# A change to a kernel

A Trainium2 kernel in raw Bass. Each change is traced through the code before it is run; then its result is given, and at the end why.

## The inputs

From the reference program:

~~~python
kernel_name = 'mk_early_fusion_d4_tok_img1024_r4_90a0c4'
~~~

The reference program's inputs, by name, type and shape:

~~~text
x: float32 [8, 256, 256, 1]
txt: float32 [8, 77, 256]
L0_tok_Wa: float32 [1024, 1]
L0_tok_ba: float32 [1]
L0_tok_Wd1: float32 [3072, 3]
L0_tok_bd1: float32 [3]
L0_tok_Wd2: float32 [12288, 3]
L0_tok_bd2: float32 [3]
L0_tok_Wd3: float32 [49152, 3]
L0_tok_bd3: float32 [3]
L0_attn_ln_g: float32 [256]
L0_attn_ln_b: float32 [256]
L0_attn_Wq: float32 [256, 256]
L0_attn_bq: float32 [256]
L0_attn_Wk: float32 [256, 256]
L0_attn_bk: float32 [256]
L0_attn_Wv: float32 [256, 256]
L0_attn_bv: float32 [256]
L0_ffn_wf: float32 [256, 256]
L0_ffn_uf: float32 [256, 256]
L0_ffn_bf: float32 [256]
L0_ffn_wi: float32 [256, 256]
L0_ffn_ui: float32 [256, 256]
L0_ffn_bi: float32 [256]
L0_ffn_wc: float32 [256, 256]
L0_ffn_uc: float32 [256, 256]
L0_ffn_bc: float32 [256]
L0_ffn_wo: float32 [256, 256]
L0_ffn_uo: float32 [256, 256]
L0_ffn_bo: float32 [256]
L0_ffn_in_c: float32 [256]
L1_attn_w_qkva: float32 [768, 256]
L1_attn_gamma: float32 [256]
L1_ffn_qweights: int32 [6, 256, 256]
L1_ffn_scales: float32 [6, 256, 16]
L1_ffn_biases: float32 [6, 256]
L1_ffn_lora_a: float32 [6, 32, 256]
L1_ffn_lora_b: float32 [6, 256, 32]
L1_ffn_ln_gamma: float32 [3, 256]
L1_ffn_ln_beta: float32 [3, 256]
L2_attn_Wq: float32 [256, 256]
L2_attn_bq: float32 [256]
L2_attn_Wk: float32 [256, 256]
L2_attn_bk: float32 [256]
L2_attn_Wv: float32 [256, 256]
L2_attn_bv: float32 [256]
L2_ffn_Wr: float32 [256, 8]
L2_ffn_br: float32 [8]
L2_ffn_W1: float32 [8, 256, 1024]
L2_ffn_W2: float32 [8, 1024, 256]
L3_attn_Wq: float32 [128, 1024]
L3_attn_Wk: float32 [128, 256]
L3_attn_Wv: float32 [128, 256]
L3_attn_Wo: float32 [1024, 256]
L3_attn_q_phase_angle: float32 [16]
L3_attn_alibi_log_slopes: float32 [16]
L3_ffn_W_sw: float32 [256, 8]
L3_ffn_b_sw: float32 [8]
L3_ffn_W1: float32 [8, 256, 1024]
L3_ffn_b1: float32 [8, 1024]
L3_ffn_W2: float32 [8, 1024, 256]
L3_ffn_b2: float32 [8, 256]
~~~

## The kernel

This version passes the check below. Parts that the changes do not touch are left out, as marked.

~~~python
from contextlib import ExitStack
import concourse.bass as bass
from concourse import mybir
F32 = mybir.dt.float32
F32R = mybir.dt.float32r
BF16 = mybir.dt.bfloat16
I32 = mybir.dt.int32
U32 = mybir.dt.uint32
ALU = mybir.AluOpType
ACT = mybir.ActivationFunctionType
AX = mybir.AxisListType
B = 8
T = 333
TT = 111
# ... lines 15 to 21 left out
E = 8
# ... lines 23 to 30 left out
class Shared:
    def __init__(self, nc, ctx, ins):
        sb = lambda name, shape, dt=F32: ctx.enter_context(nc.sbuf_tensor(name, shape, dt))
# ... lines 34 to 42 left out
    def early(self, ctx):
        sb = lambda name, shape: ctx.enter_context(self.nc.sbuf_tensor(name, shape, F32))
# ... lines 45 to 60 left out
def batch_stats(nc, vector, sh, b, src=None, dst=None):
# ... lines 62 to 71 left out
def tokenise(nc, sh, ins, h0):
    RB = 16
    n1, n2, n3 = 8 * 128, 4 * 64, 2 * 32
    with ExitStack() as ctx:
        sb = lambda name, shape, dt=F32: ctx.enter_context(nc.sbuf_tensor(name, shape, dt))
        sem = lambda name: ctx.enter_context(nc.semaphore(name))
# ... lines 78 to 95 left out
        img_in, wa_in, txt_out = (sem(n) for n in ("img_in", "wa_in", "txt_out"))
        h0_out, h_in = ([sem(f"{n}{i}") for i in range(2)] for n in ("h0_out", "h_in"))
        wd_in = [sem(f"wd_in{i}") for i in range(3)]
        dots_done, summed, z_ready, exp_done, image_ready, group_ready = (
            sem(n) for n in ("dots_done", "summed", "z_ready", "exp_done", "image_ready", "group_ready"))
        const_ready = sem("const_ready")
        block = ctx.enter_context(nc.Block())
        @block.sync
        def _(sync):
            sync.dma_start(img[:, :, :], ins["x"].rearrange("(p r) c -> p r c", r=RB)).then_inc(img_in, 16)
            for lv in (2, 1, 0):
                for b in range(B):
                    sync.dma_start(wd[lv][16 * b:16 * b + 16, :, :], ins[f"wd{lv}"]).then_inc(wd_in[lv], 16)
            sync.dma_start(h0[:, IMG:T, :], ins["txt"]).then_inc(txt_out, 16)
            sync.wait_ge(image_ready, 1)
            for b in range(B):
                sync.dma_start(h0[b, 0:IMG, :].rearrange("(p r) c -> p r c", r=RB),
                               out[16 * b:16 * b + 16, :, :]).then_inc(h0_out[b // (B // 2)], 16)
            sync.wait_ge(txt_out, 16)
            for half in range(2):
                sync.wait_ge(h0_out[half], 16 * (B // 2))
                a = half * (B // 2)
                sync.dma_start(sh.h[:, NT * a:NT * (a + B // 2), :],
                               h0[a:a + B // 2].rearrange("b (t p) c -> p (b t) c", p=TT)).then_inc(h_in[half], 16)
            sync.wait_ge(sh.weights_in, 48)
        @block.gpsimd
        def _(pool):
            nc.gpsimd.memset(sh.ident[:, :], 0.0)
            nc.gpsimd.memset(group[:, :], 1.0)
            nc.gpsimd.memset(sh.eps[:, :], EPS)
            nc.gpsimd.memset(sh.mhalf[:, :], -0.5)
            pool.drain()
            nc.gpsimd.affine_select(out=sh.ident[:, :], in_=sh.ident[:, :], compare_op=ALU.not_equal, fill=1.0,
                                    base=0, pattern=[[-1, 128]], channel_multiplier=1)
            g3 = group[:, :].rearrange("p (g r) -> p g r", r=16)
            nc.gpsimd.affine_select(out=g3, in_=g3, compare_op=ALU.is_ge, fill=0.0,
                                    base=0, pattern=[[-16, 8], [0, 16]], channel_multiplier=1)
            pool.drain()
            nc.gpsimd.affine_select(out=g3, in_=g3, compare_op=ALU.is_ge, fill=0.0,
                                    base=15, pattern=[[16, 8], [0, 16]],
                                    channel_multiplier=-1).then_inc(group_ready, 1)
        @block.scalar
        def _(act):
            act.dma_start(wa[:, :], ins["wa"]).then_inc(wa_in, 16)
            act.dma_start(gb[:, :], ins["gb"].partition_broadcast(128)).then_inc(wa_in, 16)
            act.dma_start(sh.cols[:, :, :], ins["cols"]).then_inc(sh.weights_in, 16)
            act.dma_start(sh.rows[:, :, :], ins["rows"].partition_broadcast(TT)).then_inc(sh.weights_in, 16)
            act.dma_start(sh.w[:, :, :, :], ins["w"]).then_inc(sh.weights_in, 16)
            act.wait_ge(z_ready, 1)
            nc.scalar.activation(ez[:, 0:1], z[:, 0:1], ACT.Exp, scale=-1.0)
            nc.scalar.activation(ez[:, 1:10], z[:, 1:10], ACT.Exp).then_inc(exp_done, 1)
        @block.tensor
        def _(pe):
            pe.wait_ge(group_ready, 1)
            pe.wait_ge(dots_done, 1)
            nc.tensor.matmul(ps[:, 0:10], group[:, :], dots[:, :], start=True, stop=True).then_inc(summed, 1)
        @block.vector
        def _(dve):
# ... lines 154 to 194 left out
            dve.wait_ge(exp_done, 1)
# ... lines 196 to 236 left out
def token_scale(nc, pool, sh, tmp, kind, done):
# ... lines 238 to 245 left out
        return
    g.tensor_tensor(r, a, mh, ALU.pow)
    pool.drain()
    g.tensor_tensor(b, r, r, ALU.mult)
    pool.drain()
    g.tensor_tensor(b, b, var, ALU.mult)
    pool.drain()
    if kind == "twice":
        g.tensor_tensor(b, b, eps, ALU.add)
        pool.drain()
    else:
        g.tensor_scalar(b, b, 1e-24 / D, None, ALU.max)
        pool.drain()
# ... lines 259 to 265 stand in the diff
    TE = T + 1
    HIGH = -4096
    AHEAD = 9
    with ExitStack() as ctx:
        sb = lambda name, shape, dt=F32: ctx.enter_context(nc.sbuf_tensor(name, shape, dt))
        pb = lambda name: ctx.enter_context(nc.psum_tensor(name, [128, 512], F32))
        pb2 = lambda name: ctx.enter_context(nc.psum_tensor(name, [128, 2, 512], F32))
        sem = lambda name: ctx.enter_context(nc.semaphore(name))
        halves = nc.dram_tensor("halves_scratch", [4, 2, 128, TE], F32, kind="Internal").ap()
        xn = sb("xn", [TT, NT, D])
        xT = sb("xT", [128, KT, T])
        raw = [sb(f"raw{i}", [128, T]) for i in range(2)]
        high = [sb(f"high{i}", [128, TE]) for i in range(4)]
        low = [sb(f"low{i}", [128, TE]) for i in range(4)]
        mhigh = sb("mhigh", [128, T])
        qs = [sb(f"qs{i}", [128, NPAIR, TE], F32R) for i in range(2)]
        ks = [sb(f"ks{i}", [128, NPAIR, TE], F32R) for i in range(2)]
        vS = [sb(f"vS{i}", [TT, NT, H, 32]) for i in range(2)]
        mx = [sb(f"mx{i}", [TT, NT, 128]) for i in range(2)]
        mT = [sb(f"mT{i}", [128, TE], F32R) for i in range(2)]
        spread = sb("spread", [128, 2, TT], F32R)
        sign = sb("sign", [128, 2])
        less = sb("less", [128, 1])
        PT = [sb(f"PT{i}", [TT, 2, NT, T]) for i in range(2)]
        oS = sb("oS", [128, T])
        rec = sb("rec", [TT, NT, 4])
# ... lines 292 to 305 stand in the diff
        qt = lambda a: slice(a * TT, (a + 1) * TT)
        START = [("x", 0), ("x", 1), ("qk", 0), ("qk", 1), ("qk", 2), ("qk", 3), ("v", 0), ("v", 1), ("most", 0)]
        N0 = len(START)
        AT = [(1, "x", 0), (2, "x", 1), (3, "qk", 0), (4, "qk", 1), (5, "most", 1), (6, "ot", 3), (7, "qk", 2),
              (8, "qk", 3), (9, "ot", 0), (11, "most", 2), (12, "v", 0), (13, "v", 1), (15, "ot", 1), (17, "most", 3),
              (21, "ot", 2), (23, "most", 0)]
        before = lambda kind, j: (kind, j) == ("ot", 3)
        own = lambda kind, j: kind == "ot" and j < 3 or kind == "most" and j > 0
        def begin(b):
            return N0 if isinstance(b, int) and b == 0 else 16 * b + N0 - 1
        def listed(first, last):
            return [(at, kind, j) for at, kind, j in AT
                    if not (first and before(kind, j)) and not (last and not (own(kind, j) or before(kind, j)))]
# ... lines 319 to 339 left out
        def _(sync):
# ... lines 341 to 348 left out
                for s in range(2):
                    for g, half in enumerate((0, 1, 0, 1) if n % 2 == 0 else (0, 0, 1, 1)):
                        at = 64 * s + 16 * g
                        sync.dma_start(dst[at:at + 16, J:J + 4, :].bitcast(F32),
                                       halves[n, half].rearrange("(j s d) e -> s d j e", j=4, s=2)[s]
                                       ).then_inc(stack_in[n], 16)
            def batch(b, p):
                for n in (0, 2):
                    write(b, n)
                    write(b, n + 1)
                    if n == 0 and some(b - 1):
                        sync.wait_ge(st_done, NS * (b - 1))
                    stack(b, p, n)
# ... lines 362 to 381 stand in the diff
            token_scale(nc, pool, sh, ps_tmp, "twice", scaled)
            for i in range(4):
                g.memset(high[i][:, T:TE], 0.0)
                r = g.memset(low[i][:, T:TE], 0.0)
            r.then_inc(zero_cols, 1)
            for i in range(2):
                g.memset(mT[i][:, :].bitcast(I32), 0)
                g.memset(mx[i][:, :, :], 0.0)
            for p in range(2):
                g.memset(vS[p][:, :, :, DH:32], 0.0)
            pool.drain()
# ... lines 393 to 399 stand in the diff
                g.tensor_tensor(low[n][:, 0:T], raw[n % 2][:, :], high[n][:, 0:T], ALU.subtract).then_inc(low_ready, 1)
            for n in range(4):
                lower(0, n)
            def body(b, p, first, last):
                for n in range(4):
                    if not last:
                        lower(b + 1, n)
            batches(pool, body)
        @block.vector
        def _(dve):
            v = nc.vector
            dve.wait_ge(scaled, 1)
            def norm(b):
# ... lines 413 to 426 left out
            def piece(kind, j, b, p, n):
                if kind == "qk":
                    dve.wait_ge(piece_out, n + 1)
# ... lines 430 to 435 left out
                dve.wait_ge(piece_done, n + 1)
                if kind == "v":
# ... lines 438 to 441 left out
                    r.then_inc(piece_out, 1)
                if kind == "most":
                    v.tensor_scalar(mhigh[:, :].bitcast(I32), psM[:, 0:T].bitcast(I32), HIGH, None, ALU.bitwise_and)
                    dve.drain()
                    v.scalar_tensor_tensor(mT[j % 2][:, 0:T], psM[:, 0:T], less[:, 0:1], mhigh[:, :], ALU.mult,
                                           ALU.add).then_inc(piece_out, 1)
                if kind == "ot":
# ... lines 449 to 454 left out
                    r.then_inc(piece_out, 1)
# ... lines 456 to 491 left out
        def _(act):
            s_ = nc.scalar
            def piece(kind, j, b, p, n):
                if kind == "x":
                    act.wait_ge(piece_done, n + 1)
                    s_.activation(xT[:, j, :], psM[:, 0:T], ACT.Identity, bias=sh.col("a_b", j),
                                  scale=sh.col("a_g", j)).then_inc(piece_out, 1)
                if kind == "qk":
                    act.wait_ge(piece_done, n + 1)
# ... lines 501 to 503 left out
                    s_.activation(raw[j % 2][:, :], psM[:, 0:T], ACT.Identity, bias=bias,
                                  scale=scale).then_inc(piece_out, 1)
            def exp(b, s):
                jp, a = s // NT, s % NT
                act.wait_ge(st_done, NS * b + s + 1)
                if a == 0 and some(NPAIR * b + jp - 1):
                    act.wait_ge(pv_done, NPAIR * b + jp - 1)
                s_.activation(PT[jp % 2][:, :, a, :], psT[0:TT, :, 0:T], ACT.Exp).then_inc(exp_done, 1)
            def out(b, g):
                act.wait_ge(pv_done, NPAIR * b + 2 * g + 2)
                s_.activation(oS[:, :], psO[:, 0:T], ACT.Copy).then_inc(o_out, 1)
# ... lines 515 to 530 left out
        def _(pe):
            mm = nc.tensor.matmul
            def piece(kind, j, b, p, n):
                if some(n):
                    pe.wait_ge(piece_out, n)
# ... lines 536 to 555 left out
                if kind == "ot":
                    pe.wait_ge(o_out, 4 * b + j + 1)
                    for t in range(NT):
                        r = nc.tensor.transpose(psM[0:TT, 128 * t:128 * t + 128], oS[:, qt(t)], sh.ident[:, :])
                r.then_inc(piece_done, 1)
# ... lines 561 to 571 left out
            def scores_less_most(b, p, s, first, last):
                jp, a = s // NT, s % NT
                if s % 6 == 0:
                    pe.wait_ge(piece_out, most_place(b, jp // 2, first, last) + 1)
                if some(NS * b + s):
                    pe.wait_ge(exp_done, NS * b + s)
# ... lines 578 to 584 left out
            def values(b, p, s):
                jp, a = s // NT, s % NT
                pe.wait_ge(exp_done, NS * b + s + 1)
                if s % 6 == 0 and some(4 * b + jp // 2):
                    pe.wait_ge(o_out, 4 * b + jp // 2)
# ... lines 590 to 594 left out
                if a == NT - 1:
                    r.then_inc(pv_done, 1)
# ... lines 597 to 603 left out
            def body(b, p, first, last):
                for s in range(NS):
                    if s + AHEAD < NS or not last:
                        scores(*of(b, p, s + AHEAD))
                    if s >= 2:
                        values(b, p, s - 2)
                    elif not first:
                        values(b - 1, 1 - p, NS + s - 2)
                    for args in pieces(b, p, s, first, last):
                        piece(*args)
                    scores_less_most(b, p, s, first, last)
                if last:
                    values(b, p, NS - 2)
# ... lines 617 to 623 stand in the diff
        sem = lambda name: ctx.enter_context(nc.semaphore(name))
        xn = sb("r_xn", [TT, NT, D])
        xT = sb("r_xT", [128, B, KT, T])
        c = sb("r_c", [128, KT, T])
        gates = [sb(f"r_g{i}", [128, KT, T]) for i in range(3)]
# ... lines 629 to 634 stand in the diff
             "scaled", "xn_ready", "t_done", "xT_ready", "gate_done", "act_done", "c_ready", "cu_done", "cu_out",
             "y_done", "y_added", "y_out", "back_done", "h_added"))
        block = ctx.enter_context(nc.Block())
        qt = lambda a: slice(a * TT, (a + 1) * TT)
        GATES = (("f_wf", "f_uf", "f_bf"), ("f_wi", "f_ui", "f_bi"), ("f_wc", "f_uc", "f_bc"))
# ... lines 640 to 645 stand in the diff
            v.memset(c[:, :, :], 0.0)
            dve.drain()
            for k in range(KT):
                r = v.tensor_scalar(c[:, k, :], c[:, k, :], sh.col("f_c0", k), None, ALU.add)
            r.then_inc(c_ready, 1)
            dve.wait_ge(scaled, 1)
            def norm(b):
                for t in range(NT):
                    r = v.tensor_scalar(xn[:, t, :], sh.h[:, 3 * b + t, :], sh.mv[:, 3 * b + t, 0:1],
                                        sh.rs[:, bass.ds(3 * b + t, 1)], ALU.subtract, ALU.mult)
                r.then_inc(xn_ready, 1)
            norm(0)
            def step(b, p, has_next):
# ... lines 659 to 771 left out
def scan_layer(nc, sh, quant):
    with ExitStack() as ctx:
        sb = lambda name, shape, dt=F32: ctx.enter_context(nc.sbuf_tensor(name, shape, dt))
        pb = lambda name: ctx.enter_context(nc.psum_tensor(name, [128, 512], F32))
        sem = lambda name: ctx.enter_context(nc.semaphore(name))
# ... lines 777 to 785 left out
        scaled, xn_ready, t_done, xT_ready, a_done, a_out, k_done, q_done, y_ready, back_done, h_added = (
            sem("s_" + n) for n in ("scaled", "xn_ready", "t_done", "xT_ready", "a_done", "a_out", "k_done",
                                    "q_done", "y_ready", "back_done", "h_added"))
        block = ctx.enter_context(nc.Block())
        qt = lambda a: slice(a * TT, (a + 1) * TT)
        @block.sync
        def _(sync):
            quant.load(sync)
        @block.gpsimd
        def _(pool):
            token_scale(nc, pool, sh, ps_tmp, "rms", scaled)
# ... lines 797 to 828 left out
        def _(act):
            s = nc.scalar
            def turn_out(b, p):
                for k in range(KT):
                    act.wait_ge(t_done, 2 * b + k + 1)
                    s.activation(xT[p][:, k, :], psT[k][:, 0:T], ACT.Identity, scale=sh.col("s_g", k)).then_inc(xT_ready, 1)
            turn_out(0, 0)
            def body(b, p, has_next):
                if has_next:
                    turn_out(b + 1, 1 - p)
                for m in range(KT):
                    act.wait_ge(a_done, 2 * b + m + 1)
                    act.wait_ge(y_ready, 2 * b)
                    s.activation(decay[:, m, :], psA[m][:, 0:T], ACT.Sigmoid).then_inc(a_out, 1)
            both(act, body)
# ... lines 844 to 880 left out
class Quantised:
    def __init__(self, nc, ctx, ins):
        R, self.ins = 32, ins
        sb = lambda name, shape, dt=F32: ctx.enter_context(nc.sbuf_tensor(name, shape, dt))
# ... lines 885 to 897 left out
def quantised(nc, sh, pre):
    with ExitStack() as ctx:
        sb = lambda name, shape, dt=F32: ctx.enter_context(nc.sbuf_tensor(name, shape, dt))
        pb = lambda name: ctx.enter_context(nc.psum_tensor(name, [128, 512], F32))
        sem = lambda name: ctx.enter_context(nc.semaphore(name))
# ... lines 903 to 912 left out
        scaled, lora_done, w_ready, x_ready, t_done, xT_ready, y_done, y_out, stats_ready, y_scaled, g_ready, begun, copied = (
            sem("q_" + n) for n in ("scaled", "lora_done", "w_ready", "x_ready", "t_done", "xT_ready",
                                    "y_done", "y_out", "stats_ready", "y_scaled", "g_ready", "begun", "copied"))
        block = ctx.enter_context(nc.Block())
# ... lines 917 to 919 left out
        def _(pool):
            token_scale(nc, pool, sh, ps_tmp, "plain", scaled)
            gp = nc.gpsimd
            for j in range(3):
                def stage(b, p, j=j):
                    pool.wait_ge(g_ready, B * j + b + 1)
                    pool.wait_ge(t_done, B * 2 * j + b - 1 if j > 0 or not isinstance(b, int) else 0)
                    pool.sem_inc(begun, 1)
# ... lines 928 to 932 left out
                def body(b, p, j=j):
# ... lines 934 to 936 left out
                    pool.sem_inc(begun, 1)
# ... lines 938 to 996 left out
        def _(act):
            s = nc.scalar
            for n in range(PASSES):
                def turn_out(b, p, n=n):
                    act.wait_ge(t_done, B * n + b + 1)
                    for k in range(KT):
                        src = psT[p][k][:, 0:T]
                        if n % 2 == 0:
                            r = s.activation(xT[p][:, k, :], src, ACT.Copy)
                        else:
                            r = s.activation(xT[p][:, k, :], src, ACT.Gelu, bias=sh.col(f"q_b{n // 2}", k),
                                             scale=sh.col(f"q_g{n // 2}", k))
                    r.then_inc(xT_ready, 1)
                both(act, lambda b, p, has_next: turn_out(b, p))
# ... lines 1011 to 1043 left out
def masked_attention(nc, sh, ins, experts):
    NP = 9
    LOWEST = -3.4028234663852886e38
    with ExitStack() as ctx:
        sb = lambda name, shape, dt=F32: ctx.enter_context(nc.sbuf_tensor(name, shape, dt))
        pb = lambda name: ctx.enter_context(nc.psum_tensor(name, [128, 512], F32))
        sem = lambda name: ctx.enter_context(nc.semaphore(name))
# ... lines 1051 to 1067 left out
        (scaled, consts, xn_ready, piece_done, piece_out, v_done, v_out, s_done, max_done, exp_done, t_done, pt_done,
         pv_done, h_added, row_begun) = (sem("m_" + n) for n in (
             "scaled", "consts", "xn_ready", "piece_done", "piece_out", "v_done", "v_out", "s_done", "max_done",
             "exp_done", "t_done", "pt_done", "pv_done", "h_added", "row_begun"))
        block = ctx.enter_context(nc.Block())
        qt = lambda a: slice(a * TT, (a + 1) * TT)
        @block.sync
        def _(sync):
            experts.load(sync, ins["moe1"], range(3, E))
        @block.gpsimd
        def _(pool):
            token_scale(nc, pool, sh, ps_tmp, "plain", scaled)
            nc.gpsimd.memset(mask[:, :], 0.0)
            pool.drain()
            nc.gpsimd.affine_select(out=mask[:, :], in_=mask[:, :], compare_op=ALU.not_equal, fill=LOWEST,
                                    base=2 * TT, pattern=[[-1, 5 * TT]], channel_multiplier=1).then_inc(consts, 1)
        @block.vector
        def _(dve):
# ... lines 1086 to 1100 left out
            def body(b, p, has_next):
                def row_max(u):
                    i = (p + u) % 2
                    dve.wait_ge(s_done, NT * b + u + 1)
                    dve.wait_ge(exp_done, NT * b + (u - 1 if u >= 1 else 0))
# ... lines 1106 to 1111 left out
                def turned(u):
                    i = (p + u) % 2
                    dve.wait_ge(t_done, NT * b + u + 1)
                    dve.wait_ge(pv_done, NT * b + (u - 1 if u >= 1 else 0))
                    v.tensor_copy(PT[i][:, :, :], psP[i][0:TT, 0:T].rearrange("k (a q) -> k a q", a=NT)).then_inc(pt_done, 1)
                def combine(u):
# ... lines 1118 to 1120 left out
                    dve.wait_ge(pv_done, NT * b + u + 1)
# ... lines 1122 to 1124 left out
                if has_next:
                    dve.wait_ge(piece_done, 6 * b + 2)
# ... lines 1127 to 1144 left out
        def _(act):
            s = nc.scalar
            act.wait_ge(consts, 2)
            def piece(b, p, k):
                act.wait_ge(piece_done, 6 * b + k + 1)
# ... lines 1150 to 1157 left out
                r.then_inc(piece_out, 1)
            for k in range(6):
                piece(0, 0, k)
            def body(b, p, has_next):
                def exp(u):
# ... lines 1163 to 1166 left out
                    s.activation(P[i][:, :], Sm[i][:, :], ACT.Exp, bias=nm[:, i:i + 1],
                                 accum_out=su[:, i:i + 1]).then_inc(exp_done, 1)
# ... lines 1169 to 1182 left out
        def _(pe):
            mm = nc.tensor.matmul
            def piece(b, p, k):
                if k == 0:
                    pe.wait_ge(xn_ready, b + 1)
                if k in (0, 1):
                    pe.wait_ge(piece_out, 6 * b)
                else:
                    pe.wait_ge(piece_out, 6 * b + max(2, k - 1))
# ... lines 1192 to 1200 left out
                r.then_inc(piece_done, 1)
# ... lines 1202 to 1210 left out
            def body(b, p, has_next):
# ... lines 1212 to 1217 left out
                def turn(u):
                    i = (p + u) % 2
                    pe.wait_ge(exp_done, NT * b + u + 1)
# ... lines 1221 to 1224 left out
                def product(u):
# ... lines 1226 to 1230 left out
                    r.then_inc(pv_done, 1)
# ... lines 1232 to 1237 left out
                pe.wait_ge(piece_out, 6 * b + 6)
# ... lines 1239 to 1268 left out
def router(nc, sh, ins, pre, wname, bname, capacity, o):
    NX = NTILES * E
    with ExitStack() as ctx:
        sb = lambda name, shape, dt=F32: ctx.enter_context(nc.sbuf_tensor(pre + name, shape, dt))
        pb = lambda name: ctx.enter_context(nc.psum_tensor(pre + name, [128, 512], F32))
        sem = lambda name: ctx.enter_context(nc.semaphore(pre + name))
# ... lines 1275 to 1303 left out
        scaled, wr_in, consts, xn_ready, copied, t_done, xT_ready, l_done, l_out, oh_ready, counted, m_ready, p_ready = (
            sem(n) for n in ("scaled", "wr_in", "consts", "xn_ready", "copied", "t_done", "xT_ready", "l_done", "l_out",
                             "oh_ready", "counted", "m_ready", "p_ready"))
        block = ctx.enter_context(nc.Block())
# ... lines 1308 to 1310 left out
        def _(sync):
            sync.dma_start(wr[:, :, :], ins[wname]).then_inc(wr_in, 16)
            sync.dma_start(br[:, :], ins[bname].partition_broadcast(TT)).then_inc(wr_in, 16)
        @block.gpsimd
        def _(pool):
            g = nc.gpsimd
            token_scale(nc, pool, sh, ps_tmp, "plain", scaled)
            g.iota(em8[:, :], pattern=[[1, E]], base=-E, channel_multiplier=0, allow_small_or_imprecise_dtypes=True)
            g.iota(tok[:, :], pattern=[[TT, NTILES]], base=0, channel_multiplier=1,
                   allow_small_or_imprecise_dtypes=True)
            g.iota(tno[:, :], pattern=[[1, NS]], base=0, channel_multiplier=0, allow_small_or_imprecise_dtypes=True)
            g.memset(ones[:, :], 1.0)
            g.memset(one8[:, :], 1.0)
            g.memset(again[:, :, :], 1.0)
            pool.drain()
            g.memset(again[:, :, 0:1], 0.0)
            g.affine_select(out=tri[:, :], in_=ones[:, :], compare_op=ALU.is_gt, fill=0.0, base=0,
                            pattern=[[1, TT]], channel_multiplier=-1).then_inc(consts, 1)
            def body(b, p, has_next):
                pool.wait_ge(xn_ready, b + 1)
                for t in range(NT):
                    r = g.tensor_copy(o["xall"][:, 3 * b + t, :], xn[p][:, t, :])
                r.then_inc(copied, 1)
            both(pool, body)
# ... lines 1335 to 1437 left out
        def _(act):
            s = nc.scalar
            def body(b, p, has_next):
                act.wait_ge(t_done, b + 1)
                for k in range(KT):
                    r = s.activation(xT[p][:, k, :], psT[p][k][:, 0:T], ACT.Copy)
                r.then_inc(xT_ready, 1)
            both(act, body)
            if not capacity:
                act.wait_ge(m_ready, 1)
                s.activation(o["prob"][:, :], m[:, :], ACT.Exp, scale=-1.0).then_inc(p_ready, 1)
# ... lines 1449 to 1476 left out
MOE_TILES = (B * T + E * 127) // 128
def top1_experts(nc, sh, ins, experts, xs, ys):
    FF = 1024
    with ExitStack() as ctx:
# ... lines 1481 to 1484 left out
        sem = lambda name: ctx.enter_context(nc.semaphore("t_" + name))
        with ExitStack() as c1:
            o["xall"] = c1.enter_context(nc.sbuf_tensor("t_xall", [TT, NTILES, D], F32))
            router(nc, sh, ins, "tr_", "t_wr", "t_br", 0, o)
            scatter_tokens(nc, o, xs, "ts_", lambda sync: experts.load(sync, ins["moe1"], range(0, 3)))
        with ExitStack() as c2:
            sb = lambda name, shape, dt=F32: c2.enter_context(nc.sbuf_tensor("t_" + name, shape, dt))
# ... lines 1492 to 1501 left out
            x_in = [sem(f"x_in{i}") for i in range(2)]
            y_sent = [sem(f"y_sent{i}") for i in range(2)]
            x_turned, xT_ready, h_done, g_ready, g_turned, gT_ready, y_done, y_out = (sem(n) for n in (
# ... lines 1505 to 1514 left out
            def _(sync):
                def load(s, p):
                    sync.dma_start(xb[p][:, :], xs[bass.ds(s * 128, 128), :]).then_inc(x_in[p], 16)
                load(0, 0)
                load(1, 1)
                def body(s, p, i, nx, nx2):
                    if nx2:
                        sync.wait_ge(x_turned, s + 1)
                        load(s + 2, p)
                pairs(sync, body)
            @block.scalar
            def _(act):
                sc = nc.scalar
                def body(s, p, i, nx, nx2):
                    for q in range(2):
                        act.wait_ge(h_done, 2 * s + q + 1)
                        act.wait_ge(g_turned, s)
                        sc.activation(hg[p][:, 512 * q:512 * q + 512], psH[p][q][:, :], ACT.Gelu).then_inc(g_ready, 1)
                    act.wait_ge(y_done, s + 1)
                    act.wait_ge(y_sent[p], 16 * i)
                    sc.activation(yb[p][:, :], psY[:, 0:D], ACT.Copy).then_inc(y_out, 1)
                    act.wait_ge(y_out, s + 1)
                    act.dma_start(ys[bass.ds(s * 128, 128), :], yb[p][:, :]).then_inc(y_sent[p], 16)
                pairs(act, body)
                for p in range(2):
                    act.wait_ge(y_sent[p], 16 * (NS // 2))
            @block.vector
            def _(dve):
                v = nc.vector
                def turn_out(s, p):
                    dve.wait_ge(x_turned, s + 1)
                    v.tensor_copy(xT[p][:, :, :], psT[:, 0:2 * 128].rearrange("p (k q) -> p k q", k=KT)).then_inc(xT_ready, 1)
                turn_out(0, 0)
                turn_out(1, 1)
                def body(s, p, i, nx, nx2):
                    for q in range(2):
                        dve.wait_ge(g_turned, s + 1) if q == 0 else None
                        dve.wait_ge(y_done, s)
                        v.tensor_copy(hT[:, 4 * q:4 * q + 4, :],
                                      psG[q][:, :].rearrange("p (c q) -> p c q", c=4)).then_inc(gT_ready, 1)
                    if nx2:
                        turn_out(s + 2, p)
                pairs(dve, body)
# ... lines 1558 to 1603 left out
def scatter_tokens(nc, o, xs, pre, meanwhile):
    with nc.semaphore(pre + "scattered") as scattered, nc.Block() as block:
        @block.gpsimd
        def _(pool):
            for t in range(NTILES):
                nc.gpsimd.indirect_dma_start(out=xs[:, :], out_offset=bass.IndirectOffsetOnAxis(o["slot"][:, t:t + 1], 0),
                                             in_=o["xall"][:, t, :], in_offset=None).then_inc(scattered, 16)
        @block.sync
        def _(sync):
            meanwhile(sync)
            sync.wait_ge(scattered, 16 * NTILES)
# ... lines 1615 to 1621 left out
        block = c2.enter_context(nc.Block())
        rows = o["slot"] if out is None else o["back"]
        @block.gpsimd
        def _(pool):
            for t in range(NTILES):
                nc.gpsimd.indirect_dma_start(out=y[:, t, :], out_offset=None, in_=ys[:, :],
                                             in_offset=bass.IndirectOffsetOnAxis(rows[:, t:t + 1], 0)).then_inc(fetched[t // NT], 16)
# ... lines 1629 to 1650 left out
        def _(sync):
            if out is not None:
                for b in range(B):
                    sync.wait_ge(added, b + 1)
                    sync.dma_start(out[b].rearrange("(t p) c -> p t c", p=TT),
                                   sh.h[:, NT * b:NT * b + NT, :]).then_inc(sent, 16)
                sync.wait_ge(sent, 16 * B)
H3, KVH, DH3 = 16, 4, 64
HEAD_ORDER = [(2 * (c // 4) + half) * (H3 // KVH) + c % 4 for c in range(8) for half in range(2)]
CAP = B * T // E
ROW = 2 * D + 1
def alibi_attention(nc, sh, ins, stream, xs, out):
# ... lines 1663 to 1667 left out
    with ExitStack() as ctx:
        sb = lambda name, shape, dt=F32: ctx.enter_context(nc.sbuf_tensor("l_" + name, shape, dt))
        pb = lambda name: ctx.enter_context(nc.psum_tensor("l_" + name, [128, 512], F32))
        sem = lambda name: ctx.enter_context(nc.semaphore("l_" + name))
# ... lines 1672 to 1685 left out
        Sm = sb("S", [TT, 2, 2 * T])
# ... lines 1687 to 1703 left out
        L, oh, w, before = (sb(n, [TT, NT, E]) for n in ("L", "oh", "w", "before"))
# ... lines 1705 to 1709 left out
        tok = sb("tok", [TT, NTILES])
        psA, psB, psP = (ctx.enter_context(nc.psum_tensor(f"l_{n}", [128, 2, 512], F32)) for n in ("psA", "psB", "psP"))
        psO, psM = pb("psO"), pb("psM")
        (w_in, scaled, rel_ready, ang_ready, sin_ready, slope_ready, consts, xn_ready, piece_done, piece_out, s_done,
         min_done, exp_done, rec_done, p_ready, p_last_ready, t_done, pt_done, pv_done, o_out, row_begun,
         scale_begun, wr_in, route_consts, h_done, rs_ready, row_ready, oh_ready, slot_ready, plain_ready,
         route_begun) = (sem(n) for n in (
             "w_in", "scaled", "rel_ready", "ang_ready", "sin_ready", "slope_ready", "consts", "xn_ready", "piece_done",
             "piece_out", "s_done", "min_done", "exp_done", "rec_done", "p_ready", "p_last_ready", "t_done", "pt_done",
             "pv_done", "o_out", "row_begun", "scale_begun", "wr_in", "route_consts", "h_done", "rs_ready", "row_ready",
             "oh_ready", "slot_ready", "plain_ready", "route_begun"))
        scattered, plain_sent = sem("scattered"), sem("plain_sent")
        block = ctx.enter_context(nc.Block())
# ... lines 1723 to 1732 stand in the diff
        def pieces(b, p, c, slot, first, last):
            n = N0 if first else 22 * b + 8
            for place, kind, j in AT:
                if first and earlier(kind) or last and not earlier(kind):
                    continue
                if place == 3 * c + slot:
                    return [(kind, j, *((b - 1, 1 - p) if earlier(kind) else (b + 1, 1 - p)), n)]
                n += 1
            return []
        def tail(i):
            return *LAST[i], B - 1, 1, 22 * (B - 1) + 8 + len(LAST) + i
        def batches(eng, body):
            body(0, 0, True, False)
# ... lines 1746 to 1777 left out
        def _(pool):
# ... lines 1779 to 1814 left out
            def scatter(b):
                pool.wait_ge(slot_ready, b + 1)
                pool.sem_inc(route_begun, 1)
                for t in range(NT):
                    g.indirect_dma_start(out=xs[:, :], out_offset=bass.IndirectOffsetOnAxis(slot[:, t:t + 1], 0),
# ... lines 1820 to 1834 left out
        def _(dve):
# ... lines 1836 to 1877 left out
            def piece(kind, j, b, p, n):
                if kind == "v":
                    dve.wait_ge(piece_done, n + 1)
                    v.tensor_copy(vS[p][:, j, :], psM[0:TT, 0:D]).then_inc(piece_out, 1)
                if kind == "rl":
                    route_choose(n)
                if kind == "rk":
                    route_place(b, n)
                if kind == "out":
                    dve.wait_ge(piece_done, n + 1)
                    hh = sh.h[:, 3 * b + j, :]
                    v.tensor_tensor(hh, hh, psM[0:TT, 0:D], ALU.add).then_inc(piece_out, 1)
            def route_rows(b):
                dve.wait_ge(rs_ready, b + 1)
                if some(b):
                    dve.wait_ge(scattered, 16 * NT * b)
                v.tensor_scalar(row[:, :, 2 * D], tok[:, bass.ds(3 * b, 3)], float(-B * T), None, ALU.add)
                for t in range(NT):
                    r = v.tensor_scalar(row[:, t, 0:D], sh.h[:, 3 * b + t, :], sh.mv[:, 3 * b + t, 0:1],
                                        sh.rs[:, bass.ds(3 * b + t, 1)], ALU.subtract, ALU.mult)
                r.then_inc(row_ready, 1)
            def route_choose(n):
                dve.wait_ge(piece_done, n + 1)
                v.tensor_tensor(L[:, :, :], psM[0:TT, 0:NT * E].rearrange("q (t e) -> q t e", e=E),
                                br[:, :].unsqueeze(1).to_broadcast([TT, NT, E]), ALU.add).then_inc(piece_out, 1)
# ... lines 1903 to 1914 left out
            def route_place(b, n):
                dve.wait_ge(piece_done, n + 1)
# ... lines 1917 to 1923 left out
                v.tensor_tensor(before[:, 0, :], before[:, 2, :], count[:, 2, :], ALU.add).then_inc(piece_out, 1)
                v.tensor_tensor(w[:, :, :], w[:, :, :], oh[:, :, :], ALU.mult)
                v.tensor_scalar(idx[:, :], idx[:, :], float(E), float(CAP), ALU.add, ALU.mult)
# ... lines 1927 to 1929 left out
                v.tensor_scalar(keep[:, :], sl[:, :], float(CAP), None, ALU.is_lt)
                v.tensor_scalar(drop[:, :], sl[:, :], float(CAP), None, ALU.is_ge)
                v.tensor_tensor(sl[:, :], sl[:, :], idx[:, :], ALU.add)
                v.tensor_scalar(m[:, :], tok[:, bass.ds(3 * b, 3)], float(E * CAP), None, ALU.add)
# ... lines 1934 to 1938 left out
            def rows(b, c, t):
                n = TT * (t + 1)
                for half in range(2):
                    i = 2 * t + half
                    dve.wait_ge(s_done, NU * (NC * b + c) + (i + 1 if t == 2 else 4))
                    if some(NC * b + c):
                        dve.wait_ge(exp_done, NU * (NC * b + c - 1) + i + 1)
# ... lines 1946 to 1949 left out
            def reciprocals(b, c):
                dve.wait_ge(exp_done, NU * (NC * b + c + 1))
# ... lines 1952 to 1954 left out
            def turned(b, c, part):
                u = NC * b + c
                dve.wait_ge(t_done, 2 * u + part + 1)
                if part == 0:
                    if some(u - 1):
                        dve.wait_ge(pv_done, u - 1)
# ... lines 1961 to 1973 left out
            reciprocals(0, 0)
            for t in range(NT):
                rows(0, 1, t)
            def body(b, p, first, last):
                for c in range(NC):
                    if c == 0 and not last:
                        norm(b + 1)
                    if c + 1 < NC or not last:
                        reciprocals(*of(b, p, c + 1)[::2])
                    b2, _, c2 = of(b, p, c + 2)
                    new = c + 2 < NC or not last
                    if new:
# ... lines 1986 to 1993 stand in the diff
                    if new:
                        rows(b2, c2, 2)
                    for args in pieces(b, p, c, 1, first, last):
                        piece(*args)
                    turned(b, c, 1)
                    for args in pieces(b, p, c, 2, first, last):
# ... lines 2000 to 2005 stand in the diff
                    dve.drain()
                    batch_stats(nc, dve, sh, b).then_inc(h_done, 1)
                    route_rows(b)
                    for i in range(NT, len(LAST)):
                        piece(*tail(i))
            batches(dve, body)
        @block.scalar
        def _(act):
            s_ = nc.scalar
            act.wait_ge(ang_ready, 1)
            s_.activation(cs[:, :, :], ang[:, :, :], ACT.Sin).then_inc(sin_ready, 1)
            s_.activation(slope[:, :], slope[:, :], ACT.Exp).then_inc(slope_ready, 1)
            def piece(kind, j, b, p, n):
                if kind == "x":
                    act.wait_ge(piece_done, n + 1)
                    s_.activation(xT[:, j, :], psM[:, 0:T], ACT.Copy).then_inc(piece_out, 1)
                if kind == "rx":
                    act.wait_ge(piece_done, n + 1)
                    s_.activation(rT[:, j, :], psM[:, 0:T], ACT.Copy).then_inc(piece_out, 1)
                if kind == "q":
                    act.wait_ge(piece_done, n + 1)
                    s_.activation(qT[p][:, j, :], psM[:, 0:T], ACT.Copy).then_inc(piece_out, 1)
                if kind == "k":
                    act.wait_ge(piece_done, n + 1)
                    s_.activation(kT[p][:, j, :], psM[:, 0:T], ACT.Copy).then_inc(piece_out, 1)
            def exps(b, c, t):
# ... lines 2032 to 2034 left out
                for half in range(2):
                    i = 2 * t + half
                    act.wait_ge(min_done, NU * u + i + 1)
                    s_.activation(P[c % 4][:, half, at(t):at(t + 1)], Sm[:, half, at(t):at(t + 1)], ACT.Exp,
                                  bias=nm[:, c % 2, i:i + 1], scale=-1.0,
                                  accum_out=su[:, c % 2, i:i + 1]).then_inc(exp_done, 1)
# ... lines 2041 to 2046 left out
            def out_turn(b, p, c):
                act.wait_ge(pv_done, NC * b + c + 1)
                s_.activation(oT[p][:, c, :], psO[:, 0:T], ACT.Copy).then_inc(o_out, 1)
# ... lines 2050 to 2085 left out
        def _(pe):
            mm = nc.tensor.matmul
            def piece(kind, j, b, p, n):
                if kind == "x" and j == 0:
                    pe.wait_ge(xn_ready, b + 1)
                if kind == "out" and j == 0:
                    pe.wait_ge(o_out, NC * b + NC)
                if some(n):
                    pe.wait_ge(piece_out, n)
# ... lines 2095 to 2104 left out
                if kind == "rx":
# ... lines 2106 to 2109 left out
                if kind == "rl":
# ... lines 2111 to 2114 left out
                if kind == "rk":
# ... lines 2116 to 2122 left out
                r.then_inc(piece_done, 1)
# ... lines 2124 to 2151 left out
            def values(b, p, c):
                pe.wait_ge(pt_done, 2 * (NC * b + c) + 2)
                if some(NC * b + c):
                    pe.wait_ge(o_out, NC * b + c)
# ... lines 2156 to 2160 left out
                r.then_inc(pv_done, 1)
# ... lines 2162 to 2167 left out
            pe.wait_ge(piece_out, N0)
# ... lines 2169 to 2206 left out
def capacity_experts(nc, sh, ins, stream, xs, out):
    assert CAP == T
    with ExitStack() as ctx:
        with ExitStack() as c2:
            sb = lambda name, shape, dt=F32: c2.enter_context(nc.sbuf_tensor("c_" + name, shape, dt))
            pb = lambda name: c2.enter_context(nc.psum_tensor("c_" + name, [128, 512], F32))
            sem = lambda name: c2.enter_context(nc.semaphore("c_" + name))
# ... lines 2214 to 2225 left out
            b_in = sem("b_in")
            x_in = [sem(f"x_in{i}") for i in range(2)]
            y_sent = [sem(f"y_sent{i}") for i in range(2)]
            b1_ready, x_turned, xT_ready, h_done, g_ready, y_done, y_out, hb_ready, store_begun = (sem(n) for n in (
# ... lines 2230 to 2233 left out
            def _(sync):
                def load(e, p):
                    sync.dma_start(xb[p][:, :, :], xs[bass.ds(e * CAP, CAP), :].rearrange("(t p) c -> p t c", p=TT)).then_inc(x_in[p], 16)
                load(0, 0)
                load(1, 1)
                with sync.Fori(0, E // 2 - 1) as i:
                    for p in range(2):
                        sync.wait_ge(h_done, NF * (2 * i + p + 1))
                        stream.load(sync, 2 * i + p + 2, p, 0)
                        sync.wait_ge(x_turned, 2 * i + p + 1)
                        sync.wait_ge(hb_ready, 2 * i + p + 1)
                        load(2 * i + p + 2, p)
                        sync.wait_ge(y_done, NT * (2 * i + p + 1))
                        stream.load(sync, 2 * i + p + 2, p, 1)
                for p in range(2):
                    sync.wait_ge(y_sent[p], 16 * NT * (E // 2))
# ... lines 2250 to 2256 left out
            def _(pool):
                pool.dma_start(b1[:, :, :], ins["c_b1"]).then_inc(b_in, 16)
                pool.dma_start(b2[:, :, :], ins["c_b2"].partition_broadcast(TT)).then_inc(b_in, 16)
                def body(e, p, i, has_next):
                    for t in range(NT):
                        pool.wait_ge(y_out, NT * e + t + 1)
                        pool.sem_inc(store_begun, 1)
                        nc.gpsimd.indirect_dma_start(
                            out=out.rearrange("b t c -> (b t) c"),
                            out_offset=bass.IndirectOffsetOnAxis(to[p][:, t:t + 1], 0), in_=yb[p][:, t, :],
                            in_offset=None, bounds_check=B * T - 1, oob_is_err=False).then_inc(y_sent[p], 16)
                experts2(pool, body)
# ... lines 2269 to 2293 left out
            def _(act):
                s = nc.scalar
                act.wait_ge(b1_ready, 1)
                def body(e, p, i, has_next):
                    for f in range(NF):
                        act.wait_ge(h_done, NF * e + f + 1)
                        s.activation(hT[p][:, f, :], psH[f % 4][:, 0:T], ACT.Gelu, bias=b1[:, e, f:f + 1],
                                     scale=GELU_IN).then_inc(g_ready, 1)
                experts2(act, body)
# ... lines 2303 to 2346 left out
    with nc.Block() as block:
        @block.sync
        def _(sync):
            for a, b in runs:
                sync.sem_clear(range(a, b))
def program(nc, ins, out):
    dram = lambda name, rows: nc.dram_tensor(name, [rows, D], F32, kind="Internal").ap()
    with ExitStack() as ctx:
        h0 = nc.dram_tensor("h0_scratch", [B, T, D], F32, kind="Internal").ap()
        xs, ys = dram("xs_scratch", 128 * MOE_TILES), dram("ys_scratch", 128 * MOE_TILES)
        xs2 = nc.dram_tensor("xs2_scratch", [E * CAP + B * T, ROW], F32, kind="Internal").ap()
        sh = Shared(nc, ctx, ins)
        experts = Experts(nc, ctx)
# ... lines 2360 to 2367 stand in the diff
                quantised(nc, sh, quant)
            masked_attention(nc, sh, ins, experts)
        clear_semaphores(nc)
        top1_experts(nc, sh, ins, experts, xs, ys)
        stream = Stream(nc, ctx, ins["moe2"])
        alibi_attention(nc, sh, ins, stream, xs2, out)
        capacity_experts(nc, sh, ins, stream, xs2, out)
def layout(inp):
    import numpy as np
    a = {k: np.asarray(v) for k, v in inp.items()}
    o = {}
    o["x"] = a["x"].reshape(B * IMG, IMG)
    o["txt"] = a["txt"]
# ... lines 2381 to 2419 left out
def kernel(**inputs):
# ... lines 2421 to 2425 left out
    for name, a in layout(inputs).items():
        arrays[f"in_{name}_dram"] = a
        args[name] = nc.dram_tensor(f"in_{name}_dram", a.shape, _mybir.dt.from_np(a.dtype), kind="ExternalInput").ap()
# ... lines 2429 to 2432 left out
~~~

## The check

Each version is built for the chip and then run in the instruction-level simulator with its race detector on. The run must end, and the outputs must be finite and agree with the reference within bounds. A version can fail by a data race, a semaphore race, a deadlock, NaN or inf, wrong values, a read of memory that it has not written, or a refusal by the build. The simulator fills memory that was never written with NaN and refuses most reads of bytes that still belong to an earlier tile.

## Change 1, to the kernel above

~~~diff
--- before.py
+++ after.py
@@ -259,7 +259,7 @@
     g.tensor_tensor(b, b, mh, ALU.pow)
     pool.drain()
     g.tensor_tensor(r, r, b, ALU.mult).then_inc(done, 1)
-def attention16(nc, sh, fills):
+def attention16(nc, sh):
     H, DH = 16, 16
     NPAIR = 8
     NS = NPAIR * NT
@@ -292,14 +292,13 @@
         tmp = sb("tmp", [TT, NT, 4, DH])
         ps_tmp = sb("ps_tmp", [TT, 2, NTILES])
         bq4 = sb("bq4", [128, KT])
-        zeros = sb("zeros", [128, 1792])
         psS = [pb2(f"psS{i}") for i in range(2)]
         psT = pb2("psT")
         psO, psM = pb("psO"), pb("psM")
         (scaled, consts, xn_ready, high_ready, low_ready, s_done, mx_ready, max_done, st_done, exp_done, pv_done, o_out,
-         piece_done, piece_out, begun, filled, zeros_ready, zero_cols) = (sem(n) for n in (
+         piece_done, piece_out, begun, zero_cols) = (sem(n) for n in (
              "scaled", "consts", "xn_ready", "high_ready", "low_ready", "s_done", "mx_ready", "max_done", "st_done",
-             "exp_done", "pv_done", "o_out", "piece_done", "piece_out", "begun", "filled", "zeros_ready", "zero_cols"))
+             "exp_done", "pv_done", "o_out", "piece_done", "piece_out", "begun", "zero_cols"))
         halves_out = [sem(f"halves_out{n}") for n in range(4)]
         stack_in = [sem(f"stack_in{n}") for n in range(4)]
         block = ctx.enter_context(nc.Block())
@@ -362,20 +361,10 @@
                     stack(b, p, n + 1)
             sync.wait_ge(zero_cols, 1)
             batch(0, 0)
-            sync.wait_ge(zeros_ready, 1)
-            n = 0
-            for f in fills:
-                parts = 128 if f.shape[0] % 128 == 0 else TT
-                flat = f.rearrange("(p r) c -> p (r c)", p=parts)
-                for a in range(0, flat.shape[1], 1792):
-                    m = min(1792, flat.shape[1] - a)
-                    sync.dma_start(flat[:, a:a + m], zeros[0:parts, 0:m]).then_inc(filled, 16)
-                    n += 16
             def body(b, p, first, last):
                 if not last:
                     batch(b + 1, 1 - p)
             batches(sync, body)
-            sync.wait_ge(filled, n)
         @block.gpsimd
         def _(pool):
             g = nc.gpsimd
@@ -393,7 +382,6 @@
             for p in range(2):
                 c = g.memset(vS[p][:, :, :, DH:DH + 1], 1.0)
             c.then_inc(consts, 1)
-            g.memset(zeros[:, :], 0.0).then_inc(zeros_ready, 1)
             def lower(b, n):
                 pool.wait_ge(high_ready, 4 * b + n + 1)
                 pool.sem_inc(begun, 1)
@@ -617,7 +605,7 @@
                     values(b, p, NS - 1)
                     piece(*tail())
             batches(pe, body)
-def recurrence(nc, sh):
+def recurrence(nc, sh, fills):
     with ExitStack() as ctx:
         sb = lambda name, shape, dt=F32: ctx.enter_context(nc.sbuf_tensor(name, shape, dt))
         pb = lambda name: ctx.enter_context(nc.psum_tensor(name, [128, 512], F32))
@@ -629,6 +617,8 @@
         cu = sb("r_cu", [128, KT, T])
         y = [sb(f"r_y{i}", [128, KT, T]) for i in range(2)]
         ps_tmp = sb("r_tmp", [TT, 2, NTILES])
+        zeros = sb("r_zeros", [128, 1792])
+        zeros_ready, filled = sem("r_zeros_ready"), sem("r_filled")
         ps = [pb(f"r_ps{i}") for i in range(8)]
         (scaled, xn_ready, t_done, xT_ready, gate_done, act_done, c_ready, cu_done, cu_out, y_done, y_added, y_out,
          back_done, h_added) = (sem("r_" + n) for n in (
@@ -640,6 +630,19 @@
         @block.gpsimd
         def _(pool):
             token_scale(nc, pool, sh, ps_tmp, "plain", scaled)
+            nc.gpsimd.memset(zeros[:, :], 0.0).then_inc(zeros_ready, 1)
+        @block.sync
+        def _(sync):
+            sync.wait_ge(zeros_ready, 1)
+            n = 0
+            for f in fills:
+                parts = 128 if f.shape[0] % 128 == 0 else TT
+                flat = f.rearrange("(p r) c -> p (r c)", p=parts)
+                for a in range(0, flat.shape[1], 1792):
+                    m = min(1792, flat.shape[1] - a)
+                    sync.dma_start(flat[:, a:a + m], zeros[0:parts, 0:m]).then_inc(filled, 16)
+                    n += 16
+            sync.wait_ge(filled, n)
         @block.vector
         def _(dve):
             v = nc.vector
@@ -1723,10 +1726,10 @@
         qt = lambda a: slice(a * TT, (a + 1) * TT)
         START = [("x", 0), ("x", 1), ("k", 0), ("k", 1)] + [("q", c) for c in range(NC)] + [("v", t) for t in range(NT)]
         assert len(START) == N0
-        AT = [(0, "x", 0), (1, "x", 1), (2, "k", 0), (3, "k", 1), (4, "q", 0), (5, "out", 0), (6, "q", 1),
-              (7, "out", 1), (8, "q", 2), (9, "out", 2), (10, "q", 3), (12, "q", 4), (13, "v", 0), (14, "rx", 0),
-              (15, "rx", 1), (16, "rl", 0), (17, "v", 1), (18, "rk", 0), (19, "q", 5), (20, "v", 2), (21, "q", 6),
-              (22, "q", 7)]
+        AT = [(0, "x", 0), (1, "x", 1), (2, "k", 0), (3, "k", 1), (4, "out", 0), (5, "q", 0), (7, "out", 1),
+              (8, "q", 1), (10, "out", 2), (11, "q", 2), (12, "q", 3), (13, "v", 0), (14, "q", 4), (15, "rx", 0),
+              (16, "rx", 1), (17, "rl", 0), (18, "q", 5), (19, "v", 1), (20, "rk", 0), (21, "q", 6), (22, "v", 2),
+              (23, "q", 7)]
         LAST = [("out", 0), ("out", 1), ("out", 2), ("rx", 0), ("rx", 1), ("rl", 0), ("rk", 0)]
         earlier = lambda kind: kind in ("out", "rx", "rl", "rk")
         at = lambda t: TT * (t * (t + 1) // 2)
@@ -1986,8 +1989,6 @@
                         rows(b2, c2, 0)
                     if new:
                         rows(b2, c2, 1)
-                    if c == 4 and not first:
-                        route_rows(b - 1)
                     for args in pieces(b, p, c, 0, first, last):
                         piece(*args)
                     turned(b, c, 0)
@@ -2000,6 +2001,8 @@
                         piece(*args)
                     if c == 3 and not first:
                         batch_stats(nc, dve, sh, b - 1).then_inc(h_done, 1)
+                    if c == 4 and not first:
+                        route_rows(b - 1)
                 if last:
                     for i in range(NT):
                         piece(*tail(i))
@@ -2360,8 +2363,8 @@
         with ExitStack() as early:
             sh.early(early)
             tokenise(nc, sh, ins, h0)
-            attention16(nc, sh, [xs, xs2[0:E * CAP, :]])
-            recurrence(nc, sh)
+            attention16(nc, sh)
+            recurrence(nc, sh, [xs, xs2[0:E * CAP, :]])
             with ExitStack() as middle:
                 quant = Quantised(nc, middle, ins)
                 scan_layer(nc, sh, quant)
~~~

### Trace

1. The hunks, in order:
   - `attention16` loses `fills`, the `zeros` tile, semaphores `filled` and `zeros_ready`, the sync fill loop with its two waits, and one Pool memset.
   - `recurrence` gains `fills`, SBUF `r_zeros` [128,1792], two semaphores, a Pool memset after `token_scale`, and a sync block with the fill loop.
   - `alibi_attention` gets a new `AT` table, affecting the order in which psM is used.
   - On its Vector queue, `route_rows(b - 1)` moves from before slot 0 of c = 4 to after slot 2 of c = 4.
   - `program` passes the fill list to `recurrence`.

2. Does attention16 still refer to a removed name? The tuple now unpacks 16 semaphores: scaled, consts, xn_ready, high_ready, low_ready, s_done, mx_ready, max_done, st_done, exp_done, pv_done, o_out, piece_done, piece_out, begun, zero_cols. The string list holds the same 16 in the same order. The sync queue keeps `wait_ge(zero_cols, 1)` and `batch(0, 0)`. The removed wait on `filled` covered only fill transfers, and these are gone too. `consts` is still raised by the last vS memset. The printed lines close this.

3. Does Pool need the removed memset as a separator? After `c.then_inc(consts, 1)` comes `lower(0, 0)`, which waits for `high_ready` and writes `low[n][:, 0:T]`. The zero columns are T:TE, a disjoint range, and a `pool.drain()` stands after their memsets. Nothing depended on the memset between them.

4. Who writes `r_zeros` before it is read? Pool memsets all 128 by 1792 fp32 and raises `zeros_ready` on that instruction. Sync waits for 1 before its first transfer. The Trainium skill's GPSIMD page says completion of a Pool write means that the data has landed in SBUF on all eight cores, so the increment on the memset covers the whole tile. `ps_tmp`, written by `token_scale`, is another tensor.

5. Shapes of the fill, by hand. MOE_TILES = (8*333 + 8*127)//128 = 3680//128 = 28, so xs has 3584 rows of 256. 3584 % 128 = 0, so parts = 128, r = 28 and a row is 7168 long: four transfers, each of 1792. The xs2 slice has 8*333 = 2664 rows of 513. 2664 % 128 = 104, so parts = 111, r = 24 and a row is 12312 long: starts 0, 1792, ..., 10752, the last with m = 1560, seven transfers. All stay inside `zeros[0:parts, 0:m]`. `n` ends at 176, the exact sum of eleven increments of 16.

6. Is the shared `filled` count sound with eleven transfers in flight? The DMA page warns that an intermediate count says nothing of any one transfer. Only the total 176 is awaited, and nothing else raises `filled`. That wait comes before the block and its SBUF tile end, so later writers of xs, in `scatter_tokens`, and of xs2, in `alibi_attention`, come in later blocks.

7. Do names and space hold? `sem` is defined above the new line in `recurrence`, and `r_zeros_ready` and `r_filled` are new names. Two semaphores leave attention16 and two enter here, so a total over both is unchanged. The new tile costs 7168 bytes per partition. The printed recurrence tiles come to roughly 45 KiB with it, far below what attention16 held with its 42 KiB of qs and ks, 16 KiB of PT and 12 KiB of vS. Whether lines 659 to 771 hold a second sync block is not visible; no printed line gives sync other work here.

8. Does `AT` still match the counts? New places: 0, 1, 2, 3, 4, 5, 7, 8, 10, 11, 12, 13, 14, 15, 16, 17, 18, 19, 20, 21, 22, 23, which is 22 entries, each place once and the last 23 = 3*7 + 2. By kind: x 2, k 2, q 8, v 3, out 3, rx 2, rl 1, rk 1. The first body skips the seven earlier kinds and runs 15, ending at N0 + 15 = 30 = 22*1 + 8. A middle body adds 22. The last runs 7 from 22*7 + 8 = 162 to 169, matching `tail`, which starts at 22*7 + 8 + 7.

9. Are the next batch's operands ready in time? Scores run about two chunks ahead, so (b+1, 0) is needed near c = 6. k0, k1 and q0 stand at 2, 3 and 5; q1 at 8 precedes c = 7. q7 at 23 is the last piece; chunk 7 is scored near c = 5 of the next body. In the last body no x piece runs, but `out` 0 at place 4 waits for `piece_out` at n = 162, which covers q7. v2 at 22 is covered by q7's wait for the preceding piece. The xT tile is rewritten at place 0, after piece 23 has raised `piece_done`, in queue order on PE.

10. Can `out` 0 at place 4 hang? PE waits `o_out >= NC*(b-1) + NC` = 8b at c = 1, slot 1, formerly slot 2. The Vector queue's `turned(b, 1, 0)`, before slot 1, waits `pv_done` at u - 1 = 8b, so the values of the previous batch's last chunk belong before it. The Scalar queue's `out_turn` placement and the PE body are in left-out lines, so the exact margin cannot be shown; no printed line puts either between slots 1 and 2.

11. Do the routing steps keep their order? `out` 2 now runs at place 10, c = 3 slot 1; `batch_stats(b-1)` follows slot 2 of c = 3, after the third residual add. `route_rows(b-1)` then runs at the end of c = 4, past slots 12 to 14, which hold q3, v0 and q4. rx 0 is now at 15, c = 5 slot 0, so PE can need `row` only after the Vector queue has issued it. With the old place 14 this would have closed a cycle; the table moved too. rx 1 at 16, rl at 17, rk at 20 keep their order.

12. Does the later `route_rows` overwrite a live `row`? Its own wait is `scattered >= 16*NT*(b-1)`, so the scatters through batch b-2 have completed; their slots came from rk at place 20 of the preceding body. It writes only `row`, and v0 or q4 touch neither `row` nor the statistics. `rs_ready` still guards sh.rs, with a full chunk more slack.

13. The forecast is a pass. The riskiest new access is PE's read of `row` at place 15, ordered after the moved `route_rows` at the end of c = 4; the fill is closed by `sync.wait_ge(filled, n)` at 176. The remaining doubt is a deadlock through the earlier `o_out` wait at place 4, whose deciding lines are left out.

Verdict before the run: it passes the check (chance of passing: 83 in 100).

### Result

The version failed with a data race.

~~~text
RaceCondition: Single-core race (core 0)
READ(h) without proper synchronization with prior op WRITE(h) which is DVE instruction #2326, but this READ is only synchronized with DVE instructions through #2321.
Prior Instruction I-11262 : DVE TensorTensor out=[dt.float32@h_set:R[DVE_tmp_11269][[6144, 111], [1, 256]]] in=[dt.float32@h_set:R[DVE_tmp_11269][[6144, 111], [1, 256]], dt.float32@l_psM_set:[[512, 111], [1, 256]]] op=AluOpType.add  update:S[l_piece_out]++1
Current Instruction I-11277 : DVE BNStats out=[dt.float32@moments_set+12:[[18, 111], [1, 6]]] in=[dt.float32@h_set:R[DVE_tmp_11269][[6144, 111], [1, 256]]] 
~~~

## Trying a fix

The message pairs two DVE instructions on `h`: the residual add of an `out` piece, #2326, which raises `l_piece_out`, and the BNStats read of `batch_stats`. DVE completion is known only through #2321. The new `AT` entry `(10, "out", 2)` sits at 10 = 3*3 + 1, slot 1 of c = 3; it was at 9, slot 0. Now only `turned(b, 3, 1)` and slot 2 lie between, and slot 2 holds `q` 2, which the Scalar queue evacuates. Formerly place 10 held `q` 3, whose PE wait for `piece_out` likely ordered the later `t_done` wait behind the add. Queue order alone does not protect the read. The repair needs completion of the add before `batch_stats`. A drain there keeps the new table, and the last branch already has one.

~~~diff
--- before.py
+++ after.py
@@ -2001,4 +2001,5 @@
                         piece(*args)
                     if c == 3 and not first:
+                        dve.drain()
                         batch_stats(nc, dve, sh, b - 1).then_inc(h_done, 1)
                     if c == 4 and not first:
~~~

The drain completes all three residual adds before BNStats reads them, in the same form as the printed last branch. It changes no semaphore count and waits on no other engine, so it cannot close a cycle by itself. `route_rows` then follows through `h_done` and `rs_ready`. What remains is a second race or deadlock behind this one, in the left-out routing or PE lines affected by the new places. Chance of passing: 84 in 100.

The patched version passed the check.

The run confirms that the drain closes the reported race and that no second fault shows in the simulator; the patched version was not run on a chip. The patch cures the fault and keeps the new table whole. That the PE wait before `q` 3 formerly gave the order is a guess at left-out lines, which the run did not test.

## Why change 1 failed

The deciding rule comes from the message and agrees with the Vector page of the Trainium skill: queue order does not order a same-engine read after write. Before the change, `turned(b, c, 0)` and `rows(b2, c2, 2)` also stood between the add and the statistics. A later wait on an engine that had seen the add's `piece_out` likely ordered it.

On a chip this pair is likely safe (not run). The same page measured that one intervening Vector op removes the stale read. The `turned` copy and the statistics of tiles 0 and 1 likely intervene, though those lines are not all printed.

The trace in hindsight. Step 11 went wrong. It said "`batch_stats(b-1)` follows slot 2 of c = 3, after the third residual add" and took queue order as sufficient. It noticed `out` 2 at place 10 but never asked which wait completes that add before the read. The mid-body call had no drain of its own, so its safety had to come from waits between the two, and the move shortened that stretch.

Step 11 also claimed that the old place 14 "would have closed a cycle" and that PE could need `row` only after Vector had issued it. Neither was shown from waits. Step 12's "a full chunk more slack" overstates the move, which stays inside c = 4. Step 13 named PE's read of `row` as the riskiest new access, while the access that failed was the Vector read of `h` in `batch_stats`.

Step 7's "roughly 45 KiB" is low: the printed tiles total 50,392 bytes, about 49 KiB, with no effect on the verdict. The deadlock doubt of steps 10 and 13 did not materialise; the patched version keeps the same table and passes.

To carry over. When a schedule table moves a Vector write nearer to a Vector read of the same bytes, find the wait or drain between them that covers that write; being later on the queue is not enough for the race detector.
